# A change to a kernel

A Trainium2 kernel in raw Bass. Each change is traced through the code before it is run; then its result is given, and at the end why.

## The inputs

From the reference program:

~~~python
kernel_name = 'mk_xattn_ffn_d4_seqx_r4_ba49c8'
~~~

The reference program's inputs, by name, type and shape:

~~~text
x: float32 [2, 1024, 256]
ctx_1024: float32 [2, 77, 256]
L0_xattn_Wq: float32 [256, 1024]
L0_xattn_Wkv: float32 [256, 2048]
L0_xattn_Wo: float32 [1024, 256]
L0_xattn_ln1_w: float32 [256]
L0_xattn_ln1_b: float32 [256]
L0_xattn_ln2_w: float32 [256]
L0_xattn_ln2_b: float32 [256]
L0_ffn_Wg: float32 [256, 8]
L0_ffn_bg: float32 [8]
L0_ffn_W1: float32 [8, 256, 256]
L0_ffn_b1: float32 [8, 256]
L0_ffn_W2: float32 [8, 256, 256]
L0_ffn_b2: float32 [8, 256]
L1_xattn_Wq: float32 [256, 256]
L1_xattn_bq: float32 [256]
L1_xattn_Wkv: float32 [512, 256]
L1_xattn_bkv: float32 [512]
L1_xattn_Wo: float32 [256, 256]
L1_xattn_bo: float32 [256]
L1_ffn_router_w: float32 [8, 256]
L1_ffn_router_b: float32 [8]
L1_ffn_temperature: float32 [1]
L1_ffn_wg: float32 [8, 256, 512]
L1_ffn_wp: float32 [8, 256, 512]
L1_ffn_wo: float32 [8, 512, 256]
L2_xattn_wq: float32 [256, 256]
L2_xattn_bq: float32 [256]
L2_xattn_wk: float32 [256, 256]
L2_xattn_bk: float32 [256]
L2_xattn_wv: float32 [256, 256]
L2_xattn_bv: float32 [256]
L2_xattn_wo: float32 [256, 256]
L2_xattn_bo: float32 [256]
L2_ffn_ln1_w: float32 [256]
L2_ffn_ln2_w: float32 [256]
L2_ffn_wq: float32 [256, 256]
L2_ffn_wk: float32 [256, 256]
L2_ffn_wv: float32 [256, 256]
L2_ffn_wo: float32 [256, 256]
L2_ffn_gate_w: float32 [8, 256]
L2_ffn_w1: float32 [8, 512, 256]
L2_ffn_w2: float32 [8, 256, 512]
L2_ffn_w3: float32 [8, 512, 256]
L3_ffn_phi: float32 [256, 64, 32]
L3_ffn_W: float32 [64, 256, 256]
L3_ffn_b: float32 [64, 256]
~~~

## The kernel

This version passes the check below. Parts that the changes do not touch are left out, as marked.

~~~python
from contextlib import ExitStack
import concourse.bass as bass
from concourse import mybir
ALU = mybir.AluOpType
ACT = mybir.ActivationFunctionType
F32 = mybir.dt.float32
F32R = mybir.dt.float32r
U32 = mybir.dt.uint32
AX = mybir.AxisListType
P = 128
B = 2
S = 1024
# ... lines 13 to 18 left out
TILES = T // P
# ... lines 20 to 59 left out
def norm_stage(nc, stage, consts, jobs, rms=False, early=(), arrivals=None, small=None, meanwhile=None, inverse=None):
# ... lines 61 to 64 left out
    with ExitStack() as stack:
# ... lines 66 to 68 left out
        rstd = inverse if inverse is not None else sc.sb("rstd", [P, GROUP, BLK])
        again = [n for n, job in enumerate(jobs) if job[6] is not None]
# ... lines 71 to 80 left out
        with nc.Block() as block:
# ... lines 82 to 109 left out
            def _(dve):
# ... lines 111 to 117 left out
                for n, (_, dst, t0, w, scale, _, also) in enumerate(jobs):
                    if also is not None:
# ... lines 120 to 126 left out
                    if scale is None:
# ... lines 128 to 134 left out
            def _(act):
# ... lines 136 to 142 left out
                def inverse_root(n):
                    w, twice = jobs[n][3], jobs[n][5] is not None and jobs[n][5][1]
# ... lines 145 to 161 left out
                for n, (_, dst, t0, w, _, shift, _) in enumerate(jobs):
                    for c in range(C) if shift is not None else []:
# ... lines 164 to 170 left out
def norm_jobs(src, dst, scale=None, shift=None, twice=False, also=None):
    return [(src, dst, n * BLK, BLK, scale, None if shift is None else (shift, twice), also) for n in range(NBLK)]
def wait(engine, semaphore, value):
    if not isinstance(value, int) or value > 0:
        engine.wait_ge(semaphore, value)
def latent_attention(nc, consts, x, a, ctx_n, w_qkv, w_o, norm, cleared, zeros, rows_cleared):
# ... lines 177 to 179 left out
    PIECE = KEYS // 3
    PW = PIECE + 1
    KT = S // P + 1
    QT = S // P
    UNITS = 2 * QT
# ... lines 185 to 191 left out
    PIECES = 3 * UNITS
    with ExitStack() as stack:
# ... lines 194 to 200 left out
        v_tok = sc.sb("v_tok", [P, 2, KT, P])
        part_max = sc.sb("part_max", [P, UNITS, 3])
        nmax = sc.sb("nmax", [P, UNITS])
        nmax_rows = sc.sb("nmax_rows", [UNITS, P], F32R)
        zeroed, ones_set, in_loaded, out_loaded = (sc.sem(n) for n in "zeroed ones_set in_loaded out_loaded".split())
        def clear(pool):
            pool.memset(zeros[:, :], 0.0)
            for buf in (k_two, q_two, k_one):
                pool.memset(buf[:, :, :, :].bitcast(F32), 0.0).then_inc(zeroed, 1)
            pool.wait_ge(zeroed, 3)
            for j in range(2):
                pool.memset(k_two[AUX[j]:AUX[j] + 1, :, j, :].bitcast(F32), 1.0).then_inc(ones_set, 1)
            pool.wait_ge(ones_set, 2)
            pool.memset(v_tok[:, :, :, :], 0.0)
            pool.memset(part_max[:, :, :], 0.0)
        norm([(wqkv[:, :, :, :], w_qkv[slice(0, 1)].rearrange("o p t c n -> p (o t) c n"), in_loaded),
              (wo[:, :], w_o[slice(0, 1)].rearrange("o p n -> p (o n)"), out_loaded)], clear)
        probs = sc.sb("probs", [P, 2, RING, S])
        key_sums = sc.sb("key_sums", [P, 2, S])
        logden = sc.sb("logden", [P, S])
        rden = sc.sb("rden", [P, S])
        heads = sc.sb("heads", [P, S])
        ps = sc.psum()
        names = """q_ps q_hi q_dup q_lo k_ps k_hi k_lo v_ps v_ready ctx_ps ctx_hi ctx_lo ctx_v
                   k_second piece_ps piece_max nmax_ready rows_ps rows_ready row_ready score_ps exp_ready
                   pv_ps summed den_ps logden_ready rden_ready heads_ready y_ps x_added"""
        s = {n: sc.sem(n) for n in names.split()}
        s["in_loaded"], s["out_loaded"] = in_loaded, out_loaded
        def bank_pair(b):
            return ps[:, b:b + 2, :].rearrange("p b n -> p (b n)")
        block = stack.enter_context(nc.Block())
        def units(engine, body, prologue=None):
            if prologue:
                prologue(0, 0)
            for b in range(B):
                body(b, b, b == 0, False)
            with engine.Fori(1, HP - 1) as hp:
                for b in range(B):
                    body(2 * hp + b, b, False, False)
            for b in range(B):
                body(2 * (HP - 1) + b, b, False, b == B - 1)
        @block.sync
        def _(sp):
            def load_in(pair):
                sp.dma_start(wqkv[:, :, :, :], w_qkv[pair].rearrange("o p t c n -> p (o t) c n")).then_inc(s["in_loaded"], 16)
            def load_out(pair):
                sp.dma_start(wo[:, :], w_o[pair].rearrange("o p n -> p (o n)")).then_inc(s["out_loaded"], 16)
            def send_rows(m, b):
                sp.wait_ge(s["rows_ready"], m + 1)
                for j in range(2):
                    sp.dma_start(q_two[AUX[j]:AUX[j] + 1, b, j, :].bitcast(F32).rearrange("o (t n) -> o t n", n=P),
                                 nmax_rows[j * QT:(j + 1) * QT, :].bitcast(F32)).then_inc(s["row_ready"], 16)
            def pair_of_units(hp, pair, following):
                if pair is not None:
                    sp.wait_ge(s["y_ps"], 4 * hp)
                    load_out(pair)
                if following is not None:
                    sp.wait_ge(s["v_ps"], 2 * hp + 2)
                    load_in(following)
                send_rows(2 * hp + 1, 1)
                if following is not None:
                    send_rows(2 * hp + 2, 0)
            send_rows(0, 0)
            pair_of_units(0, None, slice(1, 2))
            with sp.Fori(1, HP - 1) as hp:
                pair_of_units(hp, bass.ds(hp, 1), bass.ds(hp + 1, 1))
            pair_of_units(HP - 1, slice(HP - 1, HP), None)
            zero_rows(sp, cleared, zeros, rows_cleared)
            sp.wait_ge(rows_cleared, 16)
        @block.tensor
        def _(pe):
            def project(operand, b):
                for blk in range(2):
                    for c in range(C):
                        mm = pe.matmul(ps[:, 6 + blk, :], wqkv[:, operand, c, :],
                                       a[:, c, b * S + blk * BLK:b * S + (blk + 1) * BLK], start=c == 0, stop=c == C - 1)
                return mm
            def project_q(m, b):
                if b == 0:
                    pe.wait_ge(s["in_loaded"], 8 * m + 16)
# ... lines 281 to 290 stand in the diff
                    pe.matmul(ps[:, 3, 0:CTX], wqkv[:, 1, c, :], ctx_n[:, c, b * CTX:(b + 1) * CTX],
                              start=c == 0, stop=c == C - 1)
                for c in range(C):
                    mm = pe.matmul(ps[0:CTX, 3, P:2 * P], ctx_n[:, c, b * CTX:(b + 1) * CTX], wqkv[:, 2, c, :],
                                   start=c == 0, stop=c == C - 1)
                mm.then_inc(s["ctx_ps"], 1)
            def project_v(m, b):
                pe.wait_ge(s["k_lo"], 2 * m + 2)
                for kt in range(KT - 1):
                    for c in range(C):
                        mm = pe.matmul(bank_pair(6)[:, kt * P:(kt + 1) * P], a[:, c, b * S + kt * P:b * S + (kt + 1) * P],
                                       wqkv[:, 2, c, :], start=c == 0, stop=c == C - 1)
                mm.then_inc(s["v_ps"], 1)
            def maxima(m, b, first, count):
                for i in range(first, min(first + count, PIECES)):
                    j, qt = divmod(i // 3, QT)
                    if i == 0:
                        pe.wait_ge(s["k_second"], 2 * m + 2)
                    elif i < 3:
                        pe.wait_ge(s["v_ready"], m + 1)
                    else:
                        pe.wait_ge(s["piece_max"], PIECES * m + i - 2)
                    pe.matmul(ps[:, MAX_BANKS[i % 3], 0:PW], q_one[:, b, j, qt * P:(qt + 1) * P],
                              k_one[:, b, j, (i % 3) * PIECE:(i % 3) * PIECE + PW], start=True, stop=True)\
                      .then_inc(s["piece_ps"], 1)
# ... lines 316 to 326 stand in the diff
                    mm = pe.matmul(ps[:, 6 + blk, :], wo[:, c * P:(c + 1) * P], heads[:, blk * BLK:(blk + 1) * BLK],
                                   start=True, stop=True)
                mm.then_inc(s["y_ps"], 1)
            def values(n, b, kt):
                pe.wait_ge(s["exp_ready"], 4 * KT * n + 4 * kt + 4)
                if kt == 0:
                    wait(pe, s["heads_ready"], n)
                for blk in range(2):
                    for j in range(2):
                        mm = pe.matmul(ps[DH * j:DH * j + DH, 4 + blk, :], v_tok[:, b, kt, DH * j:DH * j + DH],
                                       probs[:, j, kt % RING, blk * BLK:(blk + 1) * BLK],
                                       start=kt == 0, stop=kt == KT - 1)
                        if (blk, j) == (1, 1):
                            mm.then_inc(s["pv_ps"], 1)
            def denominators(n):
                pe.wait_ge(s["summed"], 2 * (KT - 1) * n + 2 * (KT - 1))
                pe.wait_ge(s["exp_ready"], 4 * KT * n + 4 * KT)
                for blk in range(2):
                    for j in range(2):
                        mm = pe.matmul(ps[DH * j:DH * j + DH, DEN_BANKS[blk], :], consts["ones"][:, 0:DH],
                                       key_sums[:, j, blk * BLK:(blk + 1) * BLK], start=True, stop=True)
                mm.then_inc(s["den_ps"], 1)
            def prologue(m, b):
                project_q(m, b)
                project_k(m, b)
                project_ctx(m, b)
                project_v(m, b)
                maxima(m, b, 0, PIECES)
                rows(m)
            def body(n, b, first, last):
                m, mb = n + 1, 1 - b
                if b == 1:
                    pe.wait_ge(s["out_loaded"], 8 * n + 8)
                pe.wait_ge(s["row_ready"], 32 * n + 32)
                pe.wait_ge(s["k_second"], 2 * n + 2)
# ... lines 362 to 368 stand in the diff
                    kw = P if kt < KT - 1 else CTX
                    for j in range(2):
                        for blk in range(2):
                            cols = slice(blk * BLK, (blk + 1) * BLK)
                            half = 4 * kt + 2 * j + blk
                            if half >= 3:
                                pe.wait_ge(s["exp_ready"], 4 * KT * n + half - 2)
                            else:
                                wait(pe, s["exp_ready"], 4 * KT * n)
                            pe.matmul(ps[0:kw, half % 3, :], k_one[:, b, j, kt * P:kt * P + kw], q_one[:, b, j, cols],
                                      start=True, stop=False)
                            pe.matmul(ps[0:kw, half % 3, :], k_two[:, b, j, kt * P:kt * P + kw], q_two[:, b, j, cols],
                                      start=False, stop=True).then_inc(s["score_ps"], 1)
                            more()
                            more()
                        if (kt, j) == (0, 0) and not last:
# ... lines 385 to 396 stand in the diff
                    while done < PIECES:
# ... lines 398 to 405 stand in the diff
            def leave_last(n):
                pe.wait_ge(s["heads_ready"], n + 1)
                for c in range(C):
                    if c:
                        pe.wait_ge(s["x_added"], 2 * n + 1)
                    for blk in range(2):
                        mm = pe.matmul(ps[:, 6 + blk, :], wo[:, c * P:(c + 1) * P], heads[:, blk * BLK:(blk + 1) * BLK],
                                       start=True, stop=True)
                    mm.then_inc(s["y_ps"], 1)
            units(pe, body, prologue)
        @block.scalar
        def _(act):
            def q_hi(m, b):
                act.wait_ge(s["q_ps"], m + 1)
                for j in range(2):
                    act.activation(q_one[OWN[j], b, j, :], bank_pair(6)[OWN[j]], ACT.Copy).then_inc(s["q_hi"], 1)
            def k_hi(m, b):
                act.wait_ge(s["k_ps"], m + 1)
                for j in range(2):
                    act.activation(k_one[OWN[j], b, j, 0:S], bank_pair(6)[OWN[j]], ACT.Copy).then_inc(s["k_hi"], 1)
            def ctx_copy(m, b):
                act.wait_ge(s["ctx_ps"], m + 1)
                for j in range(2):
                    act.activation(k_one[OWN[j], b, j, S:KEYS], ps[OWN[j], 3, 0:CTX], ACT.Copy).then_inc(s["ctx_hi"], 1)
                act.activation(v_tok[0:CTX, b, KT - 1, :], ps[0:CTX, 3, P:2 * P], ACT.Copy).then_inc(s["ctx_v"], 1)
            def v_copy(m, b):
                act.wait_ge(s["v_ps"], m + 1)
                act.activation(v_tok[:, b, 0:KT - 1, :], ps[:, 6:8, :].rearrange("p b (t n) -> p (b t) n", n=P),
                               ACT.Copy).then_inc(s["v_ready"], 1)
            def prologue(m, b):
                q_hi(m, b)
                k_hi(m, b)
                ctx_copy(m, b)
                v_copy(m, b)
            def body(n, b, first, last):
                m, mb = n + 1, 1 - b
                for kt in range(KT):
                    kw = P if kt < KT - 1 else CTX
                    for j in range(2):
                        if kt >= RING:
                            act.wait_ge(s["pv_ps"], KT * n + kt - RING + 1)
                            act.wait_ge(s["summed"], 2 * (KT - 1) * n + 2 * max(kt - RING, 1))
                        for blk in range(2):
                            half = 4 * kt + 2 * j + blk
                            act.wait_ge(s["score_ps"], 4 * KT * n + half + 1)
                            act.activation(probs[0:kw, j, kt % RING, blk * BLK:(blk + 1) * BLK], ps[0:kw, half % 3, :],
# ... lines 452 to 463 stand in the diff
                    act.activation(logden[:, blk * BLK:(blk + 1) * BLK], ps[:, DEN_BANKS[blk], :],
                                   ACT.Ln).then_inc(s["logden_ready"], 1)
                act.wait_ge(s["logden_ready"], 2 * n + 2)
                act.activation(rden[:, :], logden[:, :], ACT.Exp, scale=-1.0).then_inc(s["rden_ready"], 1)
            units(act, body, prologue)
        @block.vector
        def _(dve):
            def split_q(m, b):
                for j in range(2):
                    dve.wait_ge(s["q_hi"], 2 * m + j + 1)
                    dve.tensor_tensor(q_two[OWN[j], b, j, :], bank_pair(6)[OWN[j]], q_one[OWN[j], b, j, :].bitcast(F32),
                                      ALU.subtract).then_inc(s["q_lo"], 1)
            def repeat_q(m, b):
                for j in range(2):
                    dve.tensor_copy(q_one[OTHER[j], b, j, :], q_one[OWN[j], b, j, :].bitcast(F32)).then_inc(s["q_dup"], 1)
            def prepare_k(m, b):
                for j in range(2):
                    dve.wait_ge(s["k_hi"], 2 * m + j + 1)
                    dve.tensor_tensor(k_one[OTHER[j], b, j, 0:S], bank_pair(6)[OWN[j]], k_one[OWN[j], b, j, 0:S].bitcast(F32),
                                      ALU.subtract).then_inc(s["k_lo"], 1)
                dve.wait_ge(s["ctx_v"], m + 1)
                for j in range(2):
                    dve.wait_ge(s["ctx_hi"], 2 * m + j + 1)
                    dve.tensor_tensor(k_one[OTHER[j], b, j, S:KEYS], ps[OWN[j], 3, 0:CTX],
# ... lines 488 to 493 stand in the diff
                                      ALU.max).then_inc(s["piece_max"], 1)
                dve.wait_ge(s["piece_max"], PIECES * m + PIECES)
                dve.tensor_reduce(nmax[:, :], part_max[:, :, :], AX.X, ALU.max, negate=True).then_inc(s["nmax_ready"], 1)
                wait(dve, s["row_ready"], 32 * m)
                dve.wait_ge(s["rows_ps"], m + 1)
                dve.tensor_copy(nmax_rows[:, :], ps[0:UNITS, 7, 0:P]).then_inc(s["rows_ready"], 1)
            def add(n, b, c):
                dve.wait_ge(s["y_ps"], 2 * n + c + 1)
                part = x[:, c, b * S:(b + 1) * S]
                dve.tensor_tensor(part, part, bank_pair(6), ALU.add).then_inc(s["x_added"], 1)
# ... lines 504 to 515 stand in the diff
                if last:
                    for c in range(C):
                        add(n, b, c)
                    dve.wait_ge(s["x_added"], 2 * n + 2)
            def prologue(m, b):
# ... lines 521 to 526 stand in the diff
            def body(n, b, first, last):
                for kt in range(1, KT):
                    kw = P if kt < KT - 1 else CTX
                    for j in range(2):
                        pool.wait_ge(s["exp_ready"], 4 * KT * n + 4 * kt + 2 * j + 2)
                        if kt == 1:
                            before = probs[:, j, 0, :]
                            wait(pool, s["den_ps"], n)
                        else:
                            before = key_sums[0:kw, j, :]
                            pool.wait_ge(s["summed"], 2 * (KT - 1) * n + 2 * (kt - 2) + j + 1)
                        pool.tensor_tensor(key_sums[0:kw, j, :], before, probs[0:kw, j, kt % RING, :],
                                           ALU.add).then_inc(s["summed"], 1)
            units(pool, body)
def chain(engine, sem):
    count = [0]
    def step(instruction):
        count[0] += 1
        instruction.then_inc(sem, 1)
        engine.wait_ge(sem, count[0])
    return step
def top_experts(dve, step, order, score, left, index, keep, firsts, onehots, tops):
    wide = [P, TILES, E]
    for k, hot in enumerate(onehots):
        src = left if k else score
        step(dve.tensor_reduce(tops[k], src[:, :, :], AX.X, ALU.max))
        step(dve.tensor_tensor(index[:, :, :], src[:, :, :], tops[k].unsqueeze(2).broadcast_to(wide), ALU.is_equal))
        step(dve.tensor_tensor(index[:, :, :], index[:, :, :], order[:, :].unsqueeze(1).broadcast_to(wide), ALU.mult))
        step(dve.tensor_reduce(firsts[k], index[:, :, :], AX.X, ALU.max))
        step(dve.tensor_tensor(hot, index[:, :, :], firsts[k].unsqueeze(2).broadcast_to(wide), ALU.is_equal))
        if k + 1 < len(onehots):
            step(dve.tensor_scalar(keep[:, :, :], hot, -1.0, 1.0, ALU.mult, ALU.add))
            step(dve.tensor_tensor(index[:, :, :], score[:, :, :], keep[:, :, :], ALU.mult))
            step(dve.tensor_scalar(keep[:, :, :], hot, -3.0e38, None, ALU.mult))
            step(dve.tensor_tensor(left[:, :, :], index[:, :, :], keep[:, :, :], ALU.add))
def moe(nc, name, kind, func, hidden, pairs, consts, x, y, t, plus, norm):
    K = 1 if kind == "top1" else 2
    KT = K * TILES
    N = E * KT
    SLOTS = slots_of(K)
    MOST = T // SLOT
    G = B * E
    MC = hidden // P
    RAWS = len(t["soft_raw_loaded"])
    w_rows = t[f"{name}_w"]
    ROW = w_rows.shape[1]
    W_IN, W_OUT = pairs * C * hidden, MC * D
    PIECE = 1024
    PIECES, IN_PIECES = (W_IN + W_OUT) // PIECE, -(-W_IN // PIECE)
    biased = ROW > W_IN + W_OUT
    QM = 2
    QS = MC // QM
    H = SLOT // P
    HALVES = SLOTS * H
    SCATTER = K == 1
    DW = D + 1 if SCATTER else D
    ZS, LOADS = 3, len(t["soft_tile_loaded"])
    MARK_RUNS = 4
    RUN = KT // MARK_RUNS
    ROUND = 12582912.0
    BT = BLK // P
    ER = P // NBLK
    rounds = 3 if kind == "sinkhorn" else 0
    wide = [P, TILES, E]
    rows_dram, made_dram = t[f"scratch_{name}_in"], t[f"scratch_{name}_out"]
    with ExitStack() as stack:
        sc = Scope(nc, stack, name)
        router_w = sc.sb("router_w", [P, C, ER])
        order = sc.sb("order", [P, E])
        tri = sc.sb("tri", [P, P])
        steps_c, tiles_c, part_c = sc.sb("steps_c", [P, MOST]), sc.sb("tiles_c", [P, SLOTS]), sc.sb("part_c", [P, 1])
        token_c, slot_c, count_c = sc.sb("token_c", [P, TILES]), sc.sb("slot_c", [P, HALVES]), sc.sb("count_c", [P, P])
        small = [(router_w[:, :, :], t[f"{name}_router_w"]), (order[:, :], t["c_order"]), (tri[:, :], t["c_before"]),
                 (token_c[:, :], t["c_token"]), (slot_c[:, :], t["c_slot"][:, 0:HALVES]), (count_c[:, :], t["c_count"]),
                 (steps_c[:, :], t["c_slots"][:, 0:MOST]), (tiles_c[:, :], t["c_tiles"][:, 0:SLOTS]), (part_c[:, :], t["c_part"])]
        bias = temperature = None
        if f"{name}_router_b" in t:
            bias_t = sc.sb("router_b", [P, E])
            small.append((bias_t[:, :], t[f"{name}_router_b"]))
            bias = bias_t[:, :]
# ... lines 607 to 618 left out
        w_split = sc.sb("w_split", [P, 2, 2, PIECES * PIECE], F32R)
# ... lines 620 to 646 left out
        names = """by_expert_ps by_expert_ready logits_ps dve_step act_asked act_done maxima_ready maxima_all sums_ready sums_all
                   ones_ready tok_ps tok_ready hot_ready prefix_ps rows_ready y_stored slots_ready marked table_ps tokens_ready plus_added
                   turned_ps hi_ready lo_ready w_hi_ready w_lo_ready hidden_ps active_ready product_ready
                   h_hi_ready h_lo_ready out_ps z_ready dest_ready summed back_ps x_added"""
# ... lines 651 to 705 left out
        def _(pool):
# ... lines 707 to 750 left out
            for i in range(RAWS, SLOTS):
                pool.wait_ge(s["w_lo_ready"], PIECES * (i - RAWS + 1))
# ... lines 753 to 761 left out
        def _(pe):
# ... lines 763 to 804 left out
            def into_hidden(i, q):
                n = QS * i + q
                if q == 0:
                    pe.wait_ge(s["w_lo_ready"], PIECES * i + IN_PIECES)
# ... lines 809 to 821 left out
            def out(i):
                pe.wait_ge(s["w_lo_ready"], PIECES * i + PIECES)
# ... lines 824 to 844 left out
            for g in range(NBLK):
# ... lines 846 to 849 left out
                if g >= 2:
                    pe.wait_ge(s["x_added"], g - 1)
# ... lines 852 to 857 left out
        def _(dve):
# ... lines 859 to 876 left out
            if bias is not None:
# ... lines 878 to 999 left out
            def w_lo(i, j):
                dve.wait_ge(s["w_hi_ready"], PIECES * i + j + 1)
# ... lines 1002 to 1015 left out
            def leave(i):
                dve.wait_ge(s["out_ps"], i + 1)
                if i >= ZS:
                    dve.wait_ge(z_stored[i % ZS], stored_before[i % ZS] + 16 * H * (i // ZS))
                bank = ps[:, (5, 6)[i % 2], :].rearrange("p (h d) -> p h d", h=H)
                if biased:
                    extra = raw[:, i % RAWS, W_IN + W_OUT + MC:ROW].unsqueeze(1).broadcast_to([P, H, D])
                    left = dve.tensor_tensor(z[:, i % ZS], bank, extra, ALU.add)
                else:
                    left = dve.tensor_tensor(z[:, i % ZS], bank, gate_of[:, i, :, :].broadcast_to([P, H, D]), ALU.mult)
                left.then_inc(s["z_ready"], 1)
            for j in range(PIECES):
# ... lines 1028 to 1032 left out
            for i in range(SLOTS):
                more = list(range(PIECES)) if i + 1 < SLOTS else []
                for q in range(QS):
# ... lines 1036 to 1038 left out
                    if q == 0:
                        if i:
                            leave(i - 1)
# ... lines 1042 to 1049 left out
            leave(SLOTS - 1)
            def add(g):
                dve.wait_ge(s["back_ps"], g + 1)
                part = x[:, :, g * BLK:(g + 1) * BLK]
                dve.tensor_tensor(part, part, ps[:, 1 + C * (g % 2):1 + C * (g % 2) + C, :], ALU.add).then_inc(s["x_added"], 1)
# ... lines 1055 to 1065 left out
            dve.wait_ge(s["x_added"], NBLK)
        @block.scalar
        def _(act):
# ... lines 1069 to 1094 left out
            def activate(i, q):
# ... lines 1096 to 1100 left out
                if biased:
                    for m in range(QM):
                        at = W_IN + W_OUT + QM * q + m
                        done = act.activation(active[:, n % 2, m, :], bank[:, m, :], func, bias=raw[:, i % RAWS, at:at + 1])
                else:
                    done = act.activation(active[:, n % 2], bank, func)
                done.then_inc(s["active_ready"], 1)
# ... lines 1108 to 1113 left out
            for j in range(PIECES):
# ... lines 1115 to 1117 left out
            for i in range(SLOTS):
                more = list(range(PIECES)) if i + 1 < SLOTS else []
# ... lines 1120 to 1129 left out
def context_attention(nc, name, consts, x, y, ctx, t):
# ... lines 1131 to 1137 left out
    TB = BLK // P
    PIECES = C * TILES
    RING = 3
    with ExitStack() as stack:
# ... lines 1142 to 1166 left out
        names = """zeroed k_ps k_ready own_ready quad_ready v_ps v_ready pick_ready side_ps side_read max_ps max_ready
                   score_ps exp_ready out_ps num_ready den_ready share_ready attended_ready bias_ps bias_ready y_ps x_added"""
# ... lines 1169 to 1189 left out
        def _(pe):
# ... lines 1191 to 1241 left out
            def leave(blk, c):
                pe.wait_ge(s["attended_ready"], C * blk + C)
                if blk:
                    pe.wait_ge(s["x_added"], C * (blk - 1) + c + 1)
                elif c == 0:
                    pe.wait_ge(s["bias_ready"], 1)
                for g in range(C):
                    mm = pe.matmul(ps[:, y_bank(blk, c), :], w["wo"][:, g, c * P:(c + 1) * P], attended[:, blk % 2, g, :],
                                   start=g == 0, stop=g == C - 1)
                mm.then_inc(s["y_ps"], 1)
# ... lines 1252 to 1265 left out
            pe.wait_ge(s["v_ready"], 2 * B)
# ... lines 1267 to 1282 left out
            for k in range(STEPS):
# ... lines 1284 to 1289 left out
                if k >= 6 and (k - 6) % 4 < C:
                    leave(*divmod(k - 6, 4))
            attend(STEPS - 1)
            for c in range(C):
                leave(NBLK - 1, c)
        @block.scalar
        def _(act):
# ... lines 1297 to 1307 left out
            def evict(n):
                act.wait_ge(s["out_ps"], 2 * n + 2)
                wait(act, s["attended_ready"], n)
# ... lines 1311 to 1321 left out
            for b in range(B):
                for par in range(2):
                    act.activation(v_tok[:, b, par, :, DH * par:DH * par + DH],
                                   ps[0:CTX, DEN, b * D:(b + 1) * D].rearrange("p (m a d) -> p m a d", a=2, d=DH)[:, :, par, :],
                                   ACT.Copy).then_inc(s["v_ready"], 1)
# ... lines 1327 to 1339 left out
        def _(dve):
# ... lines 1341 to 1354 left out
            def add(blk, c):
                dve.wait_ge(s["y_ps"], C * blk + c + 1)
                part = x[:, c, blk * BLK:(blk + 1) * BLK]
                dve.scalar_tensor_tensor(out=part, in0=ps[:, y_bank(blk, c), :], scalar=out_bias[:, c:c + 1], in1=part,
                                         op0=ALU.add, op1=ALU.add).then_inc(s["x_added"], 1)
# ... lines 1360 to 1366 left out
            for p in range(PIECES):
# ... lines 1368 to 1390 left out
def self_attention(nc, consts, h, r, t):
    GROUPS, NH, DH = 4, 4, 16
    HR = P // 2
    KT = S // P
    QB = S // BLK
# ... lines 1396 to 1399 left out
    PIECES = NH * KT * QB
    den, y_out, both, spread, value, piece, now, rows = "den", "y", "both", "spread", "value", "piece", "now", "rows"
    VALUES = [range(0, 2), range(2, 4), range(4, 6), range(6, 7), range(7, KT)]
    Q0, Q1, K0, K1 = 0, 2, 4, 6
    EACH = PIECES // STEPS
    HALF = PIECES // 2
# ... lines 1406 to 1408 left out
    for i in range(HALF + EARLY, PIECES):
# ... lines 1410 to 1429 left out
    UNITS = GROUPS * B
    def place_of(job, plan):
        return [j for jobs in plan for j in jobs].index(job)
    def jobs_of(first, last):
        return [[job for job in jobs if not (first and job in LEAVING) and not (last and (job[0] in AHEAD or job == (rows, 0)))]
                for jobs in schedule]
    def first_job(n, first):
        return NN if first else ALL * n + NN - NL
    def bank_at(place, plan):
        shift = 0 if plan is NEXT else NN
        return 4 + (shift + place) % 3
    with ExitStack() as stack:
# ... lines 1442 to 1488 left out
        def _(sp):
# ... lines 1490 to 1499 left out
            def in_unit(n, b, first, last, group=None, following=None):
                base, plan = first_job(n, first), jobs_of(first, last)
                send_rows(n, b, 1, base, plan)
                if group is not None:
                    sp.wait_ge(s["taken"], base + place_of((y_out, 3), plan) + 1)
                    load_out(group)
                if following is not None:
                    sp.wait_ge(s["taken"], base + place_of((value, 3), plan) + 1)
                    load_in(following)
                if not last:
# ... lines 1510 to 1524 left out
        def _(pe):
            def fill(kind, i, m, mb, left, base, place, plan=None):
                if not (isinstance(base, int) and base + place < 3):
# ... lines 1528 to 1536 left out
                elif kind == both:
                    for c in range(C):
                        mm = pe.matmul(bank, w_in[:, 0, c, :], r[:, c, mb * S + i * BLK:mb * S + (i + 1) * BLK],
# ... lines 1540 to 1545 left out
                elif kind == value:
                    for at, kt in enumerate(VALUES[i]):
                        t0 = mb * S + kt * P
# ... lines 1549 to 1551 left out
                elif kind in (piece, now):
                    b = mb if kind == piece else 1 - mb
# ... lines 1554 to 1563 left out
            def pv(n, b, i):
                blk, kt = divmod(i, KT)
                pe.wait_ge(s["exp_ready"], 2 * STEPS * n + 2 * i + 2)
                if kt == 0:
                    wait(pe, s["raw_ready"], QB * n + blk)
# ... lines 1569 to 1573 left out
            def body(n, b, first, last):
                base, place = first_job(n, first), 0
                if b == 1:
                    pe.wait_ge(s["out_loaded"], 8 * n + 8)
                    if not last:
                        pe.wait_ge(s["in_loaded"], 8 * n + 24)
                plan = jobs_of(first, last)
                for i, jobs in enumerate(plan):
                    blk, kt = divmod(i, KT)
                    done = 0
                    def pieces(count):
                        nonlocal place, done
                        while count and done < len(jobs) and jobs[done][0] in (piece, now):
                            fill(*jobs[done], n + 1, 1 - b, n - 1, base, place, plan)
                            place, done, count = place + 1, done + 1, count - 1
                    if kt == 0:
                        pe.wait_ge(s["row_ready"], 64 * n + 32 * blk + 32)
                    for pair in range(NH // 2):
# ... lines 1592 to 1594 left out
                        else:
                            wait(pe, s["exp_ready"], 2 * STEPS * n)
# ... lines 1597 to 1605 left out
                    while done < len(jobs):
                        fill(*jobs[done], n + 1, 1 - b, n - 1, base, place, plan)
                        place, done = place + 1, done + 1
                pv(n, b, STEPS - 1)
                if last:
# ... lines 1611 to 1622 left out
        def _(act):
# ... lines 1624 to 1632 left out
            def body(n, b, first, last):
                base, plan = first_job(n, first), jobs_of(first, last)
                for i, jobs in enumerate(plan):
# ... lines 1636 to 1642 left out
                    if i == INVERT_AT and not first:
# ... lines 1644 to 1647 left out
                if last:
# ... lines 1649 to 1654 left out
        def _(dve):
# ... lines 1656 to 1658 left out
            def empty(kind, i, m, mb, left, base, place, plan):
                if kind == both:
                    dve.wait_ge(s["hi_ready"], QB * m + i + 1)
                elif kind == rows:
# ... lines 1663 to 1665 left out
                    wait(dve, s["row_ready"], 64 * m - 32 * i)
# ... lines 1667 to 1671 left out
                elif kind == y_out:
                    c, blk = divmod(i, QB)
                    part = h[:, c, mb * S + blk * BLK:mb * S + (blk + 1) * BLK]
# ... lines 1675 to 1677 left out
                elif kind == spread:
                    o, blk = divmod(i, QB)
                    cells = slice(blk * BLK, (blk + 1) * BLK)
                    if i < K0:
                        op = dve.tensor_copy(q_split[:, mb, blk, o, :], bank)
                    else:
                        op = dve.tensor_scalar(k_split[:, mb, o - 2, cells], bank, k_one[:, 0:1], None, ALU.add)
                elif kind == value:
                    kts = VALUES[i]
                    op = dve.tensor_tensor(v_tok[:, mb, kts.start:kts.stop, :],
# ... lines 1688 to 1699 left out
            def body(n, b, first, last):
                base, place = first_job(n, first), 0
                plan = jobs_of(first, last)
                for step, jobs in enumerate(plan):
                    if step == 0 and not first:
                        take_values(n - 1, QB - 1)
                    if step == DIVIDE_AT and not first:
# ... lines 1707 to 1712 left out
                if last:
# ... lines 1714 to 1727 left out
def align_stage(nc, consts, x, y, ctx, t, rstd, ctx_rows, total, early_loaded):
# ... lines 1729 to 1737 left out
    with ExitStack() as stack:
# ... lines 1739 to 1755 left out
        names = """ctx_squared norm_ps norm_ready rest_ready sums_ready prod_ps dist2_ready dist_ready cost_ready wave_filled
                   hi_ready lo_ready edge_ready above_ready row_ready ends_set end_loaded move_ready
                   back_edge leaving_ready enter_ready path_ready out_ps x_added"""
# ... lines 1759 to 1776 left out
        def send_path(engine, b):
            for first, count in ((SPLIT, CTX - SPLIT), (0, SPLIT)):
                for chunk in reversed(range(CK)):
                    at = chunk + first
                    engine.wait_ge(s["path_ready"], SLOTS - at)
                    engine.dma_start(path_rows[first:first + count, b, columns(chunk)].bitcast(F32),
# ... lines 1783 to 1848 left out
        def _(dve):
# ... lines 1850 to 1898 left out
            for i, n in enumerate(LATER):
                dve.wait_ge(s["out_ps"], i + 1)
                part = x[:, :, n * BLK:(n + 1) * BLK]
                dve.tensor_tensor(part, part, ps[:, C * i:C * i + C, :], ALU.add).then_inc(s["x_added"], 1)
            dve.wait_ge(s["x_added"], NBLK)
def slots_stage(nc, consts, x, y, t, phi, phi_loaded, out):
# ... lines 1905 to 1907 left out
    TB = S // P
# ... lines 1909 to 1912 left out
    with ExitStack() as outer:
# ... lines 1914 to 2134 left out
        with ExitStack() as stack:
            sc = Scope(nc, stack, "H3")
            RING = 4
            BT = BLK // P
# ... lines 2139 to 2142 left out
            s = {n: sc.sem(n) for n in "made_hi made_lo share_hi share_lo used x_added stored".split()}
# ... lines 2144 to 2147 left out
            def part_of(b, g, half):
                first = b * TB + half * BT
                return logits[:, first:first + BT, g * P:(g + 1) * P]
# ... lines 2151 to 2153 left out
            def _(sp):
                for blk in range(NBLK):
                    sp.wait_ge(s["x_added"], blk + 1)
# ... lines 2157 to 2171 left out
            def _(dve):
                def add(b):
                    dve.wait_ge(s["used"], HALVES * G * (b + 1))
                    for half in range(HALVES):
                        blk = b * HALVES + half
                        part = x[:, :, blk * BLK:(blk + 1) * BLK]
                        dve.tensor_tensor(part, part, ps[:, C * blk:C * blk + C, :], ALU.add).then_inc(s["x_added"], 1)
# ... lines 2179 to 2376 left out
~~~

## The check

Each version is built for the chip and then run in the instruction-level simulator with its race detector on. The run must end, and the outputs must be finite and agree with the reference within bounds. A version can fail by a data race, a semaphore race, a deadlock, NaN or inf, wrong values, a read of memory that it has not written, or a refusal by the build. The simulator fills memory that was never written with NaN and refuses most reads of bytes that still belong to an earlier tile.

## Change 1, to the kernel above

~~~diff
--- before.py
+++ after.py
@@ -281,10 +281,7 @@
                 wait(pe, s["logden_ready"], 2 * m - 2)
                 project(0, b).then_inc(s["q_ps"], 1)
             def project_k(m, b):
-                if isinstance(m, int) and m < 2:
-                    pe.wait_ge(s["q_lo"], 2 * m + 2)
-                else:
-                    pe.wait_ge(s["x_added"], 2 * m - 2)
+                pe.wait_ge(s["q_lo"], 2 * m + 2)
                 project(1, b).then_inc(s["k_ps"], 1)
             def project_ctx(m, b):
                 for c in range(C):
@@ -316,11 +313,11 @@
             def rows(m):
                 pe.wait_ge(s["nmax_ready"], m + 1)
                 pe.transpose(ps[0:UNITS, 7, 0:P], nmax[:, :], consts["ident"][:, :]).then_inc(s["rows_ps"], 1)
-            def leave(n, c, q_after=None):
+            def leave(n, c, v_after=None):
                 if c == 0:
                     pe.wait_ge(s["heads_ready"], n + 1)
-                    if q_after is not None:
-                        pe.wait_ge(s["q_lo"], 2 * q_after + 2)
+                    if v_after is not None:
+                        pe.wait_ge(s["v_ready"], v_after + 1)
                 else:
                     pe.wait_ge(s["x_added"], 2 * n + 1)
                 for blk in range(2):
@@ -362,7 +359,7 @@
                 done = 0
                 def more():
                     nonlocal done
-                    if not last and kt >= 4 and done < PIECES:
+                    if not last and kt >= 3 and done < PIECES:
                         maxima(m, mb, done, 1)
                         done += 1
                 for kt in range(KT):
@@ -385,12 +382,12 @@
                             project_q(m, mb)
                         if kt == 2 and not first:
                             leave(n - 1, j, None if last else m)
-                        if (kt, j) == (3, 0) and not last:
+                        if (kt, j) == (1, 0) and not last:
                             project_k(m, mb)
                             project_ctx(m, mb)
                         if j and kt:
                             values(n, b, kt - 1)
-                        if (kt, j) == (3, 1) and not last:
+                        if (kt, j) == (1, 1) and not last:
                             project_v(m, mb)
                 if not last:
                     kt = KT
@@ -398,8 +395,7 @@
                         more()
                     rows(m)
                 values(n, b, KT - 1)
-                if last:
-                    pe.wait_ge(s["x_added"], 2 * n)
+                wait(pe, s["x_added"], 0 if first else 2 * n)
                 denominators(n)
                 if last:
                     leave_last(n)
@@ -452,12 +448,12 @@
                                            ACT.Exp, scale=1.0 / 8.0).then_inc(s["exp_ready"], 1)
                         if last:
                             continue
+                        if (kt, j) == (0, 0):
+                            q_hi(m, mb)
                         if (kt, j) == (1, 0):
-                            q_hi(m, mb)
-                        if (kt, j) == (3, 0):
                             k_hi(m, mb)
                             ctx_copy(m, mb)
-                        if (kt, j) == (3, 1):
+                        if (kt, j) == (1, 1):
                             v_copy(m, mb)
                 act.wait_ge(s["den_ps"], n + 1)
                 for blk in range(2):
@@ -488,6 +484,7 @@
                                       k_one[OWN[j], b, j, S:KEYS].bitcast(F32), ALU.subtract).then_inc(s["ctx_lo"], 1)
                 for j in range(2):
                     dve.tensor_copy(k_two[OWN[j], b, j, 0:KEYS], k_one[OWN[j], b, j, 0:KEYS].bitcast(F32)).then_inc(s["k_second"], 1)
+            def find_maxima(m):
                 for i in range(PIECES):
                     dve.wait_ge(s["piece_ps"], PIECES * m + i + 1)
                     dve.tensor_reduce(part_max[:, i // 3, i % 3:i % 3 + 1], ps[:, MAX_BANKS[i % 3], 0:PIECE], AX.X,
@@ -504,12 +501,13 @@
             def body(n, b, first, last):
                 if not last:
                     split_q(n + 1, 1 - b)
+                    repeat_q(n + 1, 1 - b)
+                    prepare_k(n + 1, 1 - b)
                 if not first:
                     for c in range(C):
                         add(n - 1, 1 - b, c)
                 if not last:
-                    repeat_q(n + 1, 1 - b)
-                    prepare_k(n + 1, 1 - b)
+                    find_maxima(n + 1)
                 dve.wait_ge(s["rden_ready"], n + 1)
                 dve.wait_ge(s["pv_ps"], KT * n + KT)
                 dve.tensor_tensor(heads[:, :], bank_pair(4), rden[:, :], ALU.mult).then_inc(s["heads_ready"], 1)
@@ -521,6 +519,7 @@
                 split_q(m, b)
                 repeat_q(m, b)
                 prepare_k(m, b)
+                find_maxima(m)
             units(dve, body, prologue)
         @block.gpsimd
         def _(pool):
~~~

### Trace

1. Hunks, in order.
 - `project_k`: the wait becomes `q_lo >= 2m+2` for every m; the branch that waited `x_added >= 2m-2` goes. Banks 6 and 7.
 - `leave`: `q_after`/`q_lo` becomes `v_after`, waiting `v_ready >= v_after+1`. Banks 6 and 7.
 - `more`: maxima start at kt 3 instead of 4. Banks `MAX_BANKS`.
 - PE body: `project_k` and `project_ctx` move from (3,0) to (1,0), `project_v` from (3,1) to (1,1). Banks 6, 7, 3.
 - Before `denominators`: `wait(pe, s["x_added"], 0 if first else 2 * n)` in every body.
 - ACT: `q_hi` to (0,0), `k_hi`/`ctx_copy` to (1,0), `v_copy` to (1,1).
 - DVE: the piece loop is split into `find_maxima`; the body order is now split_q, repeat_q, prepare_k, add c=0 and c=1, find_maxima. The prologue calls both parts.

2. Does the new order on the queues deadlock? Take n=1, m=2, KT=9 (S/P+1). PE at (0,0) issues project_q after `logden_ready >= 2`, set by ACT in body 0. ACT after the exps of (0,0) runs q_hi on q_ps=3. DVE split_q follows, giving q_lo=6. PE at (1,0) waits exactly `q_lo >= 6`, then project_k gives k_ps=3. ACT after the exps of (1,0) runs k_hi and ctx_copy; the ctx matmuls were issued directly behind project_k. DVE prepare_k gives k_lo=6; PE at (1,1) waits `2*2+2=6` and runs project_v. Before it stands `values(n, b, 0)`, which needs only exp_ready 36+4 and `heads_ready >= 1`, both available. ACT v_copy at (1,1) waits v_ps=3. PE at (2,0) waits `heads_ready >= 1` and `v_ready >= 3`. No cycle closes.

3. Do the projections in banks 6 and 7 overwrite one another? q is read by q_hi and split_q; q_lo=2m+2 is behind both, since split_q waits on q_hi. k is read by k_hi and prepare_k; k_lo=2m+2 is behind both. v is read by v_copy; the leave waits v_ready. The y of c=0 is read by add c=0; leave c=1 waits `x_added >= 2*(n-1)+1`. These closings hold in the unrolled trips and, by the same formulas, in the hardware loop.

4. What follows y of c=1 in banks 6 and 7? In the old order project_k at (3,0) waited `x_added >= 2*m-2`, which is 2n, meaning both adds of unit n-1. That wait is now removed and the leave is the last writer of banks 6 and 7 before the maxima. The new `x_added` wait stands after `rows(m)` and after `values(n, b, KT - 1)`, so it cannot guard the first pieces.

5. Which banks do the pieces use? The definition of `MAX_BANKS` is among the lines left out. The printed lines narrow it: scores rotate over `half % 3`, banks 0 to 2; values accumulate in banks 4 and 5 over the whole unit; ctx uses bank 3. Pieces 1 and 2 wait `v_ready`, raised by v_copy, which reads banks 6 and 7 (the v projection); piece 0 waits `k_second`, which follows the ctx subtraction out of bank 3. Pieces three apart wait on each other by `piece_max >= PIECES*m + i - 2`, so the three banks are distinct. With eight banks, the three free of scores and values are 3, 6 and 7, and pieces 1 and 2 lie in 6 and 7.

6. Body n=1, m=2, by hand around the suspicion. At (2,1), after the four score matmuls of that j, PE runs `leave(0, 1, 2)`: it waits `x_added >= 1` and writes banks 6 and 7 with y of c=1, raising y_ps to 2. Then `values(1, b, 1)`. At (3,0), blk 0: half=12, the score wait is `exp_ready >= 36+10`, two matmuls, then `more()` twice, now allowed at kt 3. Piece 0 waits `k_second >= 6`. Piece 1 waits `v_ready >= 3`, already met because leave c=0 waited on it, and writes `ps[:, 6, 0:PW]`. After blk 1's scores, piece 2 writes bank 7; it repeats the wait on `v_ready` and nothing else.

7. Meanwhile DVE runs `add(0, 1-b, 1)`: `dve.wait_ge(s["y_ps"], 2)`, then a tensor_tensor reading `bank_pair(6)`, 1024 fp32 columns, and raises x_added to 2. Does any PE wait between leave c=1 and piece 1 imply x_added=2? The waits are `exp_ready` (ACT), `heads_ready >= 1` (older, from body 0), `k_second >= 6` and `v_ready >= 3`. k_second is raised in prepare_k, which DVE now issues before the adds, so it says nothing of add c=1. The exps after (2,1) depend on score_ps, and on pv_ps/summed for ring slots, which come from PE and Pool, not from the add. So no path orders the read of banks 6 and 7 before the piece writes.

8. Could program order on DVE help? `find_maxima` stands behind the adds, but its first effect on PE is piece 3's wait `piece_max >= PIECES*m + 1`. Pieces 1 and 2 need no piece_max. Thus from piece 3 on the adds are covered; pieces 1 and 2 are bare. The Trainium skill's PSUM page states that a TensorE write and a VectorE read on one bank and quadrant at once collide, and that the hardware does not arbitrate. Even without simultaneity, an early piece would replace y with scores of the next unit.

9. How wide is the exposure? It applies to every body with neither `first` nor `last`: n=1, all Fori trips, and the next-to-last unit. In body 0 no leave runs, and v_ready alone suffices there. In the last body no maxima run; the denominators wait `x_added >= 2n` and leave_last waits heads_ready, so that end is closed.

10. Remaining places. k_one and k_two of batch mb are overwritten earlier, but k_hi waits on k_ps, raised behind all PE score reads of unit n-1 for that batch. v_tok's overwrite waits v_ps, behind `values(n-1, ..., KT-1)`. sp's load_in waits v_ps, which follows q, k, ctx and v on PE. `part_max` is written after DVE's own previous nmax reduction; DVE later passed the rows_ps wait, which is behind nmax_ready. The new waits name existing semaphores with reachable totals (x_added reaches 2n after the adds of n-1). No operand shape changes and no storage is added.

11. Weighing. The missing order between add c=1's read of banks 6 and 7 and pieces 1 and 2 exists on every schedule of body 1, the first place it can be met, with the race detector on. Wrong values are only the secondary consequence when a piece wins. The forecast is a data race in PSUM between the VectorE add and the TensorE piece matmul.

Verdict before the run: it fails with a data race (chance of passing: 4 in 100).

### Result

The version failed with a data race.

~~~text
PsumBankConflict: PSUM bank conflict (core 0): DVE READ(A_banks) and the earlier PE WRITE(A_banks) both use PSUM bank 6, partitions 0-31, and nothing orders them: the earlier instruction is PE instruction #357 and engine DVE is only synchronized with PE instructions through #349.
Prior Instruction I-795 :  PE Matmult wait:S[A_v_ready]>=3 out=[dt.float32@A_banks_set+3072:[[4096, 128], [1, 368]]] in=[dt.float32r@A_k_one_set+367:[[4408, 128], [1, 368]], dt.float32r@A_q_one_set:[[4096, 128], [1, 128]]] start_tensor_calc=True stop_tensor_calc=True tile_size=(128, 128) tile_position=(0, 0)  update:S[A_piece_ps]++1
Current Instruction I-3626 : DVE TensorTensor wait:S[A_y_ps]>=2 out=[dt.float32@g_x_set+2048:[[4096, 128], [1, 1024]]] in=[dt.float32@g_x_set+2048:[[4096, 128], [1, 1024]], dt.float32@A_banks_set+3072:[[4096, 128], [1, 1024]]] op=AluOpType.add  update:S[A_x_added]++1
~~~

## Trying a fix

Steps 7 and 8 found this fault: I-795 is piece 1, with `A_v_ready>=3` (m=2) and offset 3072, bank 6; I-3626 is `add(0, 0, 1)` with `A_y_ps>=2`. Pieces 1 and 2 need `x_added >= 2 * m - 2` directly before their matmuls.

~~~diff
--- before.py
+++ after.py
@@ -306,4 +306,5 @@
                     elif i < 3:
                         pe.wait_ge(s["v_ready"], m + 1)
+                        wait(pe, s["x_added"], 2 * m - 2)
                     else:
                         pe.wait_ge(s["piece_max"], PIECES * m + i - 2)
~~~

For m=2 the wait is for 2, both adds of unit 0, and the same formula serves the loop; for m=0 and m=1 `wait` issues nothing. No cycle appears: the adds need only `y_ps` from leaves already issued, and `prepare_k` before them needs work of kt 1. Piece 0 likely lies in bank 3 and needs no new wait. The remaining risk is a second race from the earlier projections. Chance of passing: 87 in 100.

The patched version passed the check.

The run confirms that the added order closes the reported race and brings no deadlock; the patched version was not run on a chip. It cures the fault. Piece 1, and the PE work queued behind it, now waits for the adds of unit n-1. The wait is needed at piece 1; piece 2 stands behind it on PE, so its own copy adds nothing. The forecast's bank 3 for piece 0 is an inference, since `MAX_BANKS` is left out.

## Why change 1 failed

Before the change the y of c=1 in banks 6 and 7 was protected by `pe.wait_ge(s["x_added"], 2 * m - 2)` in `project_k` at (3,0), behind both leaves and ahead of the pieces. The deciding rule, from the message and the Trainium skill's PSUM page, is that a TensorE write and a VectorE read of one bank and quadrant need an order. A chip is exposed to a collision or to lost y (not run).

The trace in hindsight. Two details of the trace are loose, and neither changes the verdict. Step 7 counts `heads_ready >= 1` among the waits between leave c=1 and piece 1, but `values` waits on it only at `kt == 0` and `leave` only at c=0, so it stands earlier. Step 10 says that `v_tok`'s overwrite waits `v_ps`, but its context tile is written by `ctx_copy`, which waits `ctx_ps`; that too is behind the values of unit n-1. Steps 4 and 7 decided the verdict.

Step 5 worked out the banks although the definition of `MAX_BANKS` is left out. The message confirms bank 6 for piece 1; bank 7 for piece 2 stays an inference. The trace named no second fault, and the run of the patched version showed none.

To carry over. When an instruction that carried a wait is moved earlier or loses the wait, list the later writers of the same memory that relied on it. Check that each is still ordered after the earlier readers, by its own wait or by one ahead of it on its queue; here the reader is the add of y for c=1.
